# A change to a kernel

A Trainium2 kernel in raw Bass. Each change is traced through the code before it is run; then its result is given, and at the end why.

## The inputs

From the reference program:

~~~python
kernel_name = 'mk_conv_preact_d2_conv_nhwc768_r4_aff2fd'
~~~

The reference program's inputs, by name, type and shape:

~~~text
x: float32 [1, 16, 16, 192]
L0_conv_wq: float32 [192, 192]
L0_conv_bq: float32 [192]
L0_conv_wk: float32 [192, 192]
L0_conv_bk: float32 [192]
L0_conv_wv: float32 [192, 192]
L0_conv_bv: float32 [192]
L0_conv_wo: float32 [192, 192]
L0_conv_bo: float32 [192]
L0_conv_rel_pos_h: float32 [31, 16]
L0_conv_rel_pos_w: float32 [31, 16]
L1_conv_W_qkv: float32 [576, 192]
L1_conv_b_qkv: float32 [576]
L1_conv_A_q: float32 [4, 192]
L1_conv_B_q: float32 [192, 4]
L1_conv_A_v: float32 [4, 192]
L1_conv_B_v: float32 [192, 4]
L1_conv_rel_h: float32 [31, 16]
L1_conv_rel_w: float32 [31, 16]
L1_conv_W_proj: float32 [192, 192]
L1_conv_b_proj: float32 [192]
~~~

## The kernel

This version passes the check below.

~~~python
from contextlib import ExitStack
import concourse.bass as bass
from concourse import mybir
F32 = mybir.dt.float32
F32R = mybir.dt.float32r
ALU = mybir.AluOpType
ACT = mybir.ActivationFunctionType
AX = mybir.AxisListType
LAYERS = 2
P = 128
HW = 16
T = HW * HW
TT = T // P
C = 192
CH = 96
NC = C // CH
NH = 12
D = C // NH
G4 = 4
NG = NH // G4
PAIRS = NH // 2
GROUP = C // 32
R = 2 * HW - 1
RANK = 4
EPS = 1e-5
SCALE = [float(D) ** 0.5, float(D) ** -0.5]
LORA_SCALE = 1.0 / RANK
VW = 32
def attention_layers(nc, x, w_in0, w_out0, w_in1, w_out1, lora, rel, out):
    ctx = ExitStack()
    with ctx:
        def sb(name, shape, dt=F32):
            return ctx.enter_context(nc.sbuf_tensor(name, shape, dt))
        def sem(name):
            return ctx.enter_context(nc.semaphore(name))
        ident = sb("ident", [P, P])
        ident_r = sb("ident_r", [P, P], F32R)
        busy = sb("busy", [P, P], mybir.dt.bfloat16)
        gavg = sb("gavg", [CH, CH])
        gdev = sb("gdev", [CH, CH])
        warm = sb("warm", [1, 1])
        pow_exp = sb("pow_exp", [CH, NC])
        onehot = sb("onehot", [P, HW, HW])
        head_mask = sb("head_mask", [P, G4])
        pick_q = sb("pick_q", [P, G4, 64], F32R)
        pick_k = sb("pick_k", [P, G4, 64], F32R)
        pick_rh = sb("pick_rh", [P, G4, 64], F32R)
        pick_rl = sb("pick_rl", [P, G4, 64], F32R)
        ones4_raw = sb("ones4_raw", [4, 2, P])
        ones4 = sb("ones4", [4, 2, P], F32R)
        win = [sb(f"win{l}", [CH + 1, NC, 3 * C]) for l in range(LAYERS)]
        wout = [sb(f"wout{l}", [P, 2, C]) for l in range(LAYERS)]
        lora_ab = sb("lora_ab", [RANK, 4, C])
        rel_raw = sb("rel_raw", [P, LAYERS, 2 * R])
        rel_hi = sb("rel_hi", [P, LAYERS, 2 * R], F32R)
        rel_lo = sb("rel_lo", [P, LAYERS, 2 * R], F32R)
        table = [sb(f"table{l}", [P, 2, 2, R, G4], F32R) for l in range(LAYERS)]
        xt = [sb(f"xt{l}", [CH, NC, T]) for l in range(LAYERS)]
        stats = sb("stats", [CH, LAYERS, NC, 6])
        mv = sb("mv", [CH, LAYERS, NC, 2])
        gmean = sb("gmean", [CH, LAYERS, NC])
        ev = sb("ev", [CH, LAYERS, NC])
        vare = sb("vare", [CH, LAYERS, NC])
        rstd = sb("rstd", [CH, LAYERS, NC])
        xn = sb("xn", [CH + 1, NC, T])
        zq = sb("zq", [P, NG, T], F32R)
        zk = sb("zk", [P, NG, T], F32R)
        va = sb("va", [P, TT, NH, VW])
        rr_hi = sb("rr_hi", [P, NG, T], F32R)
        rr_lo = sb("rr_lo", [P, NG, T], F32R)
        qs = sb("qs", [P, NH, T], F32R)
        ks = sb("ks", [P, NH, T], F32R)
        nm = sb("nm", [P, PAIRS, 2, TT])
        nmhl = sb("nmhl", [P, PAIRS, TT, 2, 2], F32R)
        nmt = sb("nmt", [4, PAIRS, T], F32R)
        pt = sb("pt", [P, PAIRS, 2, TT, T])
        ot = sb("ot", [P, NG, T])
        rinv = sb("rinv", [P, NG, TT, G4])
        on = sb("on", [P, TT, C])
        ont = sb("ont", [P, 2, T])
        res = sb("res", [P, TT, C])
        ps = ctx.enter_context(nc.psum_tensor("ps", [P, 8, 512], F32))
        ld_x, ld_rel, ld_lora, stored = (sem(n) for n in ("ld_x", "ld_rel", "ld_lora", "stored"))
        ld_win = [sem(f"ld_win{l}") for l in range(LAYERS)]
        ld_wout = [sem(f"ld_wout{l}") for l in range(LAYERS)]
        zeroed, made_ident, made_gavg, made_ones4, made_ones, made_va = (sem(n) for n in (
            "zeroed", "made_ident", "made_gavg", "made_ones4", "made_ones", "made_va"))
        made_gdev, made_mask, made_pick = (sem(n) for n in ("made_gdev", "made_mask", "made_pick"))
        pick_zero, made_keys, made_ident_r, made_busy = (sem(n) for n in (
            "pick_zero", "made_keys", "made_ident_r", "made_busy"))
        (gn_ps, qk_ps, v_ps, rel_ps, k_ps, q_ps, r_ps, s_ps, st_ps, nmt_ps, o_ps, oq_ps, ont_ps,
         y_ps, lora_ps) = (sem(n) for n in (
            "gn_ps", "qk_ps", "v_ps", "rel_ps", "k_ps", "q_ps", "r_ps", "s_ps", "st_ps", "nmt_ps",
            "o_ps", "oq_ps", "ont_ps", "y_ps", "lora_ps"))
        (warmed, xt_sb, relhi_sb, z_hi, rr_hi_sb, moved_act, nmt_sb, p_sb, ont_sb,
         ot_act, res_act) = (sem(n) for n in (
            "warmed", "xt_sb", "relhi_sb", "z_hi", "rr_hi_sb", "moved_act", "nmt_sb", "p_sb",
            "ont_sb", "ot_act", "res_act"))
        (rello_sb, tab_sb, bn, var_sb, ev_sb, mean_sb, xn_sb, z_lo, v_sb, rr_lo_sb, moved_dve,
         max_sb, nm_hi, nm_lo, ot_sb, ri_sb, on_sb, wl_sb, res_dve) = (sem(n) for n in (
            "rello_sb", "tab_sb", "bn", "var_sb", "ev_sb", "mean_sb", "xn_sb", "z_lo", "v_sb",
            "rr_lo_sb", "moved_dve", "max_sb", "nm_hi", "nm_lo", "ot_sb", "ri_sb", "on_sb",
            "wl_sb", "res_dve"))
        rstd_sb = sem("rstd_sb")
        X_BANK = [3, 4]
        GN_BANK, VAR_BANK = 6, [7, 2]
        V_BANK = [3, 0]
        REL_BANK = 4
        K_BANK, Q_BANK, R_BANK = [0, 1, 2], [3, 5, 2], [4, 6, 7]
        S_BANK = [0, 1]
        ST_BANK = [3, 5]
        O_BANK, NM_BANK = [2, 2, 1], 7
        ONT_BANK = [7, 2]
        Y_BANK = 3
        LORA_BANK = [0, 7]
        ACT_MOVES = [("k", 0, 0), ("k", 1, 0), ("k", 1, 1), ("k", 2, 0), ("k", 2, 1),
                     ("q", 0, 0), ("r", 0, 0), ("q", 1, 0), ("q", 1, 1), ("r", 1, 0), ("r", 1, 1),
                     ("r", 2, 0), ("r", 2, 1), ("q", 2, 0), ("q", 2, 1)]
        DVE_MOVES = [("k", 0, 1), ("q", 0, 1), ("r", 0, 1)]
        BUSY_WITH_MAXIMA = [8, 5]
        BUSY_AT_START = 33
        BUSY_BEFORE_MEANS, BUSY_BEFORE_VARIANCE, BUSY_BEFORE_QK = [0, 5], [8, 9], [17, 14]
        ON_ROWS = [P, C - P]
        out_tokens = out.rearrange("b h w c -> (b h w) c").rearrange("(t p) c -> p t c", p=P)
        block = ctx.enter_context(nc.Block())
        @block.sync
        def _(sp):
            sp.dma_start(xt[0][:, :, :], x.rearrange("(k p) t -> p k t", p=CH)).then_inc(ld_x, 16)
            for l, (w_in, w_out) in enumerate(((w_in0, w_out0), (w_in1, w_out1))):
                for ic in range(NC):
                    sp.dma_start(win[l][0:CH, ic, :], w_in[ic * CH:(ic + 1) * CH, :]).then_inc(ld_win[l], 16)
                sp.dma_start(win[l][CH:CH + 1, 0, :], w_in[C:C + 1, :]).then_inc(ld_win[l], 16)
                if l == 0:
                    sp.dma_start(rel_raw[:, :, :], rel).then_inc(ld_rel, 16)
                    sp.dma_start(lora_ab[:, :, :], lora).then_inc(ld_lora, 16)
                sp.dma_start(wout[l][:, 0, :], w_out[0:P, :]).then_inc(ld_wout[l], 16)
                sp.dma_start(wout[l][0:C - P, 1, :], w_out[P:C, :]).then_inc(ld_wout[l], 16)
                sp.dma_start(wout[l][C - P:C - P + 1, 1, :], w_out[C:C + 1, :]).then_inc(ld_wout[l], 16)
            sp.wait_ge(res_act, 1)
            sp.wait_ge(res_dve, 1)
            sp.dma_start(out_tokens, res[:, :, :]).then_inc(stored, 16)
            sp.wait_ge(stored, 16)
        def rel_src(which, half):
            v = ps[0:64, REL_BANK + 2 * which + half, 0:8 * NG * HW]
            if which == 0:
                return v.rearrange("p (h g w) -> p g h w", g=NG, w=HW)
            return v.rearrange("p (w g h) -> p g h w", g=NG, h=HW)
        def rel_dst(tile, which, half):
            v = tile[64 * which:64 * which + 64, :, :].rearrange("p g (h w) -> p g h w", w=HW)
            return v[:, :, 8 * half:8 * half + 8, :] if which == 0 else v[:, :, :, 8 * half:8 * half + 8]
        def chunk_rows(which, g):
            m = 64 * (g + NG * which)
            return ps[m % P:m % P + 64, m // P, 0:T]
        def move_args(l, move):
            kind, g, odd = move
            bank, tile, r, done = {"k": (K_BANK, ks, 0, k_ps), "q": (Q_BANK, qs, 0, q_ps),
                                   "r": (R_BANK, qs, 64, r_ps)}[kind]
            return (tile[r:r + 64, G4 * g + odd:G4 * g + odd + 3:2, :],
                    ps[64 * odd:64 * odd + 64, bank[g], :].rearrange("p (u t) -> p u t", t=T),
                    done, NG * l + g + 1)
        @block.gpsimd
        def _(pool):
            def inverse_deviation(l):
                pool.wait_ge(var_sb, l + 1)
                pool.tensor_tensor(rstd[:, l, :], vare[:, l, :], pow_exp[:, :],
                                   ALU.pow).then_inc(rstd_sb, 1)
            pool.memset(ident[:, :], 0.0).then_inc(zeroed, 1)
            pool.wait_ge(zeroed, 1)
            pool.affine_select(out=ident[:, :], in_=ident[:, :], compare_op=ALU.not_equal, fill=1.0,
                               base=0, pattern=[[-1, P]], channel_multiplier=1).then_inc(made_ident, 1)
            pool.memset(gavg[:, :], 1.0 / GROUP).then_inc(zeroed, 1)
            pool.wait_ge(zeroed, 2)
            gv = gavg[:, :].rearrange("p (g k) -> p g k", k=GROUP)
            pool.affine_select(out=gv, in_=gv, compare_op=ALU.is_ge, fill=0.0, base=0,
                               pattern=[[-GROUP, CH // GROUP], [0, GROUP]],
                               channel_multiplier=1).then_inc(zeroed, 1)
            pool.wait_ge(zeroed, 3)
            pool.affine_select(out=gv, in_=gv, compare_op=ALU.is_ge, fill=0.0, base=GROUP - 1,
                               pattern=[[GROUP, CH // GROUP], [0, GROUP]],
                               channel_multiplier=-1).then_inc(made_gavg, 1)
            pool.memset(pow_exp[:, :], -0.5).then_inc(zeroed, 1)
            pool.memset(onehot[:, :, :], 0.0).then_inc(zeroed, 1)
            for n, steps in enumerate(([-1, 0], [0, -1], [-1, 0], [0, -1])):
                pool.wait_ge(zeroed, 5 + n)
                pool.affine_select(out=onehot[:, :, :], in_=onehot[:, :, :], compare_op=ALU.not_equal,
                                   fill=1.0, base=-(64 + D * n), pattern=[[s_, HW] for s_ in steps],
                                   channel_multiplier=1).then_inc(zeroed, 1)
            inverse_deviation(0)
            pool.memset(va[:, :, :, D:VW], 0.0).then_inc(zeroed, 1)
            pool.memset(ones4_raw[:, :, :], 1.0).then_inc(zeroed, 1)
            pool.wait_ge(zeroed, 11)
            pool.memset(va[:, :, :, D:D + 1], 1.0).then_inc(made_va, 1)
            pool.affine_select(out=ones4_raw[:, :, :], in_=ones4_raw[:, :, :],
                               compare_op=ALU.is_ge, fill=0.0, base=0, pattern=[[-2, 2], [0, P]],
                               channel_multiplier=1).then_inc(zeroed, 1)
            pool.wait_ge(zeroed, 12)
            pool.affine_select(out=ones4[:, :, :], in_=ones4_raw[:, :, :],
                               compare_op=ALU.is_ge, fill=0.0, base=1, pattern=[[2, 2], [0, P]],
                               channel_multiplier=-1).then_inc(made_ones4, 1)
            inverse_deviation(1)
        @block.scalar
        def _(act):
            def copy(dst, src, scale=1.0):
                return act.activation(dst, src, ACT.Copy, scale=scale)
            def layer_input():
                for ic in range(NC):
                    act.wait_ge(bn, 4 + ic + 1)
                    copy(xt[1][:, ic, :], ps[0:CH, X_BANK[ic], 0:T]).then_inc(xt_sb, 1)
            act.activation(warm[:, :], nc.const_aps.scalar_like(0.0, warm[:, :]), ACT.Exp).then_inc(warmed, 1)
            act.wait_ge(made_ident, 1)
            by_head = ident[:, :].rearrange("p (s j c) -> p j s c", s=2, j=G4)
            by_pos = ident[:, :].rearrange("p (k j) -> p j k", j=G4)
            copy(ident_r[:, :], ident[:, :]).then_inc(made_ident_r, 1)
            for n in range(2):
                copy(pick_k[:, :, :].rearrange("p j (s r c) -> p r j s c", s=2, r=2)[:, n],
                     by_head).then_inc(made_pick, 1)
            act.wait_ge(ld_rel, 16)
            for l in range(LAYERS):
                copy(rel_hi[:, l, :], rel_raw[:, l, :], scale=1.0 / SCALE[l]).then_inc(relhi_sb, 1)
            for n in range(2):
                copy(pick_q[:, :, :].rearrange("p j (r s c) -> p r j s c", s=2, r=2)[:, n],
                     by_head).then_inc(made_pick, 1)
            copy(pick_rh[:, :, 0:32], by_pos).then_inc(made_pick, 1)
            copy(pick_rl[:, :, 32:64], by_pos).then_inc(made_pick, 1)
            def key_onehots(n):
                act.wait_ge(zeroed, 9)
                copy(ks[64:P, 3 * n:3 * n + 3, :], onehot[64:P, :, :].rearrange("p a b -> p (a b)")
                     .unsqueeze(1).to_broadcast([64, 3, T])).then_inc(made_keys, 1)
            def move(l, n):
                dst, src, done, count = move_args(l, ACT_MOVES[n])
                act.wait_ge(done, count)
                copy(dst, src).then_inc(moved_act, 1)
            def max_rows(l, p):
                act.wait_ge(nmt_ps, PAIRS * l + p + 1)
                copy(nmt[:, p, :], ps[0:4, NM_BANK, 0:T]).then_inc(nmt_sb, 1)
            def probabilities(l, p):
                act.wait_ge(st_ps, PAIRS * l + p + 1)
                act.activation(pt[:, p, :, :, :].rearrange("p a k t -> p a (k t)"),
                               ps[:, ST_BANK[p % 2]:ST_BANK[p % 2] + 2, :], ACT.Exp,
                               scale=SCALE[l]).then_inc(p_sb, 1)
            for l in range(LAYERS):
                if l == 0:
                    for n in range(3):
                        key_onehots(n)
                else:
                    layer_input()
                for which in range(2):
                    for g in range(NG):
                        act.wait_ge(qk_ps, 3 * l + (64 * (g + NG * which)) // P + 1)
                        copy((zq, zk)[which][0:64, g, :], chunk_rows(which, g)).then_inc(z_hi, 1)
                    if l == 0 and which == 1:
                        key_onehots(3)
                for which in range(2):
                    for half in range(2):
                        act.wait_ge(rel_ps, 4 * l + 2 * which + half + 1)
                        copy(rel_dst(rr_hi, which, half), rel_src(which, half)).then_inc(rr_hi_sb, 1)
                    if which == 0:
                        for n in range(3):
                            move(l, n)
                for n in range(3, 13):
                    move(l, n)
                max_rows(l, 0)
                for n in range(13, 15):
                    move(l, n)
                for p in range(PAIRS):
                    probabilities(l, p)
                    if p == 0:
                        max_rows(l, 1)
                    if p + 2 < PAIRS:
                        max_rows(l, p + 2)
                for n, r0 in ((2, 0), (3, 64)):
                    act.wait_ge(o_ps, 4 * l + n + 1)
                    copy(ot[r0:r0 + 64, 2, :], ps[r0:r0 + 64, O_BANK[2], 0:T]).then_inc(ot_act, 1)
                for kc in range(2):
                    act.wait_ge(ont_ps, 2 * l + kc + 1)
                    copy(ont[0:ON_ROWS[kc], kc, :],
                         ps[0:ON_ROWS[kc], ONT_BANK[kc], 0:T]).then_inc(ont_sb, 1)
            act.wait_ge(y_ps, NC + 1)
            copy(res[:, 0, :], ps[:, Y_BANK, 0:C]).then_inc(res_act, 1)
        @block.vector
        def _(dve):
            dve.memset(busy[:, :], 0.0).then_inc(made_busy, 1)
            dve.memset(xn[CH:CH + 1, 0, :], 1.0).then_inc(made_ones, 1)
            dve.memset(ont[C - P:C - P + 1, 1, :], 1.0).then_inc(made_ones, 1)
            dve.memset(pick_rh[:, :, 32:64].bitcast(F32), 0.0).then_inc(pick_zero, 1)
            dve.memset(pick_rl[:, :, 0:32].bitcast(F32), 0.0).then_inc(pick_zero, 1)
            dve.wait_ge(made_ident, 1)
            dve.tensor_reduce(head_mask[:, :], ident[:, :].rearrange("p (s j c) -> p j s c", s=2, j=G4),
                              AX.XY, ALU.add).then_inc(made_mask, 1)
            dve.wait_ge(made_gavg, 1)
            dve.tensor_tensor(gdev[:, :], ident[0:CH, 0:CH], gavg[:, :], ALU.subtract).then_inc(made_gdev, 1)
            def move(l, n):
                dst, src, done, count = move_args(l, DVE_MOVES[n])
                dve.wait_ge(done, count)
                dve.tensor_copy(dst, src).then_inc(moved_dve, 1)
            def normalise(l, g):
                dve.wait_ge(oq_ps, NG * l + g + 1)
                q = ps[:, O_BANK[g], T:2 * T].rearrange("p (t j d) -> p t j d", t=TT, j=G4)
                dve.reciprocal(rinv[:, g, :, :], q[:, :, :, D]).then_inc(ri_sb, 1)
                dve.wait_ge(ri_sb, NG * l + g + 1)
                dve.tensor_tensor(
                    on[:, :, 64 * g:64 * g + 64].rearrange("p t (j d) -> p t j d", d=D), q[:, :, :, 0:D],
                    rinv[:, g, :, :].unsqueeze(3).to_broadcast([P, TT, G4, D]), ALU.mult).then_inc(on_sb, 1)
            def maxima(l, p):
                for a in range(2):
                    dve.wait_ge(s_ps, NH * l + 2 * p + a + 1)
                    dve.tensor_reduce(nm[:, p, a, :], ps[:, S_BANK[a], :].rearrange("p (t k) -> p t k", k=T),
                                      AX.X, ALU.max, negate=True).then_inc(max_sb, 1)
                by_tile = nm[:, p, :, :].rearrange("p a t -> p t a")
                dve.wait_ge(max_sb, NH * l + 2 * p + 2)
                dve.tensor_copy(nmhl[:, p, :, :, 0], by_tile).then_inc(nm_hi, 1)
                dve.wait_ge(nm_hi, PAIRS * l + p + 1)
                dve.tensor_tensor(nmhl[:, p, :, :, 1], by_tile, nmhl[:, p, :, :, 0].bitcast(F32),
                                  ALU.subtract).then_inc(nm_lo, 1)
            def out_columns(l, g):
                dve.wait_ge(o_ps, 4 * l + g + 1)
                dve.tensor_copy(ot[:, g, :], ps[:, O_BANK[g], 0:T]).then_inc(ot_sb, 1)
            def values(l, t):
                dve.wait_ge(v_ps, TT * l + t + 1)
                dve.tensor_copy(va[:, t, :, 0:D], ps[:, V_BANK[t], 0:C].rearrange("p (h d) -> p h d", d=D)
                                ).then_inc(v_sb, 1)
            def lora(s):
                dve.wait_ge(ld_win[1], 48)
                dve.wait_ge(lora_ps, s + 1)
                cols = win[1][0:CH, :, 2 * s * C:(2 * s + 1) * C]
                dve.scalar_tensor_tensor(
                    out=cols, in0=ps[0:CH, LORA_BANK[s], 0:2 * C].rearrange("p (k n) -> p k n", k=NC),
                    scalar=LORA_SCALE, in1=cols, op0=ALU.mult, op1=ALU.add).then_inc(wl_sb, 1)
            for l in range(LAYERS):
                for ic in range(NC):
                    if l == 0:
                        dve.wait_ge(ld_x, 16)
                        source = xt[0][:, ic, :]
                    else:
                        dve.wait_ge(y_ps, ic + 1)
                        source = ps[0:CH, X_BANK[ic], 0:T]
                    dve.bn_stats(stats[:, l, ic, :], source).then_inc(bn, 1)
                for ic in range(NC):
                    dve.wait_ge(bn, 4 * l + ic + 1)
                    dve.bn_aggr(mv[:, l, ic, :], stats[:, l, ic, :]).then_inc(bn, 1)
                dve.wait_ge(bn, 4 * l + 4)
                dve.wait_ge(gn_ps, 2 * l + 1)
                for ic in range(NC):
                    dev = ps[0:CH, GN_BANK, 2 + ic:3 + ic]
                    dve.scalar_tensor_tensor(out=ev[:, l, ic:ic + 1], in0=dev, scalar=dev,
                                             in1=mv[:, l, ic, 1:2],
                                             op0=ALU.mult, op1=ALU.add).then_inc(ev_sb, 1)
                dve.tensor_copy(gmean[:, l, :], ps[0:CH, GN_BANK, 0:2]).then_inc(mean_sb, 1)
                dve.wait_ge(gn_ps, 2 * l + 2)
                dve.tensor_scalar(vare[:, l, :], ps[0:CH, VAR_BANK[l], 0:2], EPS, None,
                                  ALU.add).then_inc(var_sb, 1)
                dve.wait_ge(mean_sb, l + 1)
                if l == 1:
                    lora(0)
                    dve.wait_ge(xt_sb, NC)
                dve.wait_ge(rstd_sb, l + 1)
                for ic in range(NC):
                    dve.tensor_scalar(xn[0:CH, ic, :], xt[l][:, ic, :], gmean[:, l, ic:ic + 1],
                                      rstd[:, l, ic:ic + 1], ALU.subtract, ALU.mult).then_inc(xn_sb, 1)
                if l == 1:
                    lora(1)
                if l == 0:
                    dve.wait_ge(relhi_sb, LAYERS)
                    for k in range(LAYERS):
                        dve.scalar_tensor_tensor(out=rel_lo[:, k, :], in0=rel_raw[:, k, :],
                                                 scalar=1.0 / SCALE[k], in1=rel_hi[:, k, :].bitcast(F32),
                                                 op0=ALU.mult, op1=ALU.subtract).then_inc(rello_sb, 1)
                    dve.wait_ge(made_mask, 1)
                    for k in range(LAYERS):
                        dve.wait_ge(rello_sb, k + 1)
                        for part, half in enumerate((rel_hi, rel_lo)):
                            dve.tensor_tensor(
                                table[k][:, part, :, :, :].rearrange("p s r j -> p (s r) j"),
                                half[:, k, :].bitcast(F32).unsqueeze(2).to_broadcast([P, 2 * R, G4]),
                                head_mask[:, :].unsqueeze(1).to_broadcast([P, 2 * R, G4]),
                                ALU.mult).then_inc(tab_sb, 1)
                for which in range(2):
                    for g in range(NG):
                        z = (zq, zk)[which]
                        dve.wait_ge(z_hi, 6 * l + NG * which + g + 1)
                        dve.tensor_tensor(z[64:P, g, :], chunk_rows(which, g), z[0:64, g, :].bitcast(F32),
                                          ALU.subtract).then_inc(z_lo, 1)
                values(l, 0)
                for which in range(2):
                    for half in range(2):
                        n = 4 * l + 2 * which + half + 1
                        dve.wait_ge(rr_hi_sb, n)
                        dve.tensor_tensor(rel_dst(rr_lo, which, half), rel_src(which, half),
                                          rel_dst(rr_hi, which, half).bitcast(F32),
                                          ALU.subtract).then_inc(rr_lo_sb, 1)
                    if which == 0:
                        move(l, 0)
                move(l, 1)
                values(l, 1)
                move(l, 2)
                for p in range(PAIRS):
                    maxima(l, p)
                out_columns(l, 0)
                normalise(l, 0)
                out_columns(l, 1)
                normalise(l, 1)
                normalise(l, 2)
            dve.wait_ge(y_ps, NC + 2)
            dve.tensor_copy(res[:, 1, :], ps[:, Y_BANK + 1, 0:C]).then_inc(res_dve, 1)
        @block.tensor
        def _(pe):
            mm = pe.matmul
            def keep_busy(n, bank=5):
                for _ in range(n):
                    mm(ps[:, bank, 0:P], busy[:, :], busy[:, :], start=True, stop=True)
            pe.wait_ge(made_busy, 1)
            keep_busy(BUSY_AT_START)
            def group_means(l):
                pe.wait_ge(bn, 4 * l + 4)
                pe.wait_ge(made_gavg, 1)
                pe.wait_ge(made_gdev, 1)
                mm(ps[0:CH, GN_BANK, 0:2], gavg[:, :], mv[:, l, :, 0], start=True, stop=True)
                mm(ps[0:CH, GN_BANK, 2:4], gdev[:, :], mv[:, l, :, 0], start=True,
                   stop=True).then_inc(gn_ps, 1)
            def group_variance(l):
                pe.wait_ge(ev_sb, 2 * l + 2)
                mm(ps[0:CH, VAR_BANK[l], 0:2], gavg[:, :], ev[:, l, :], start=True,
                   stop=True).then_inc(gn_ps, 1)
            def moved(l, *moves):
                for engine_moves, signal in ((ACT_MOVES, moved_act), (DVE_MOVES, moved_dve)):
                    last = max((engine_moves.index(m) + 1 for m in moves if m in engine_moves), default=0)
                    if last:
                        pe.wait_ge(signal, len(engine_moves) * l + last)
            def both(kind, g):
                return (kind, g, 0), (kind, g, 1)
            def key_rows(l, g):
                if g == 0:
                    pe.wait_ge(made_pick, 2)
                    pe.wait_ge(z_lo, 6 * l + 6)
                for u in range(2):
                    last = mm(ps[:, K_BANK[g], u * T:(u + 1) * T],
                              pick_k[:, 2 * u:2 * u + 2, :].rearrange("p j n -> p (j n)"), zk[:, g, :],
                              start=True, stop=True)
                last.then_inc(k_ps, 1)
            def query_rows(l, g):
                if g == 0:
                    pe.wait_ge(made_pick, 6)
                    pe.wait_ge(v_sb, TT * l + 1)
                elif g == 1:
                    pe.wait_ge(rr_lo_sb, 4 * l + 4)
                else:
                    moved(l, *both("k", 2))
                for u in range(2):
                    last = mm(ps[:, Q_BANK[g], u * T:(u + 1) * T],
                              pick_q[:, 2 * u:2 * u + 2, :].rearrange("p j n -> p (j n)"), zq[:, g, :],
                              start=True, stop=True)
                last.then_inc(q_ps, 1)
            def relative_rows(l, g):
                pe.wait_ge(pick_zero, 2)
                if g > 0:
                    pe.wait_ge(rr_lo_sb, 4 * l + 4)
                else:
                    pe.wait_ge(rr_lo_sb, 4 * l + 1)
                for part, (pick, rr, split) in enumerate(((pick_rh, rr_hi, rr_hi_sb), (pick_rl, rr_lo, rr_lo_sb))):
                    pe.wait_ge(split, 4 * l + 4)
                    for u in range(2):
                        last = mm(ps[:, R_BANK[g], u * T:(u + 1) * T],
                                  pick[:, 2 * u:2 * u + 2, :].rearrange("p j n -> p (j n)"), rr[:, g, :],
                                  start=(part == 0 and u == 0), stop=(part == 1), skip_group_check=True)
                last.then_inc(r_ps, 1)
            def scores(l, p, heads=(0, 1)):
                if p == 0 and 0 in heads:
                    pe.wait_ge(made_keys, 4)
                    moved(l, *(m for g in range(NG) for m in both("k", g)))
                    pe.wait_ge(v_sb, TT * l + 2)
                moved(l, *both("q", p // 2), *both("r", p // 2))
                for a in heads:
                    if p >= 1:
                        pe.wait_ge(max_sb, NH * l + 2 * p + a - 1)
                    for t in range(TT):
                        last = mm(ps[:, S_BANK[a], t * T:(t + 1) * T],
                                  qs[:, 2 * p + a, t * P:(t + 1) * P], ks[:, 2 * p + a, :],
                                  start=True, stop=True)
                    last.then_inc(s_ps, 1)
            def scores_t(l, p):
                if p == 0:
                    moved(l, *both("q", 0), *both("r", 0))
                elif p == 1:
                    moved(l, *both("q", 1), *both("r", 1))
                else:
                    pe.wait_ge(p_sb, PAIRS * l + p - 1)
                for a in range(2):
                    for t in range(TT):
                        mm(ps[:, ST_BANK[p % 2] + a, t * T:(t + 1) * T],
                           ks[:, 2 * p + a, t * P:(t + 1) * P], qs[:, 2 * p + a, :],
                           start=(t == 0), stop=False, skip_group_check=True)
            def turn_max(l, p):
                if p == 0:
                    pe.wait_ge(made_ident_r, 1)
                    moved(l, *both("r", 2))
                else:
                    pe.wait_ge(nmt_sb, PAIRS * l + p)
                pe.wait_ge(nm_lo, PAIRS * l + p + 1)
                for t in range(TT):
                    last = mm(ps[0:4, NM_BANK, t * P:(t + 1) * P],
                              nmhl[:, p, t, :, :].rearrange("p a s -> p (a s)"), ident_r[:, :],
                              start=True, stop=True)
                last.then_inc(nmt_ps, 1)
            def add_max(l, p):
                if l == 0 and p == 0:
                    pe.wait_ge(made_ones4, 1)
                pe.wait_ge(nmt_sb, PAIRS * l + p + 1)
                for a in range(2):
                    for t in range(TT):
                        last = mm(ps[:, ST_BANK[p % 2] + a, t * T:(t + 1) * T], ones4[:, a, :], nmt[:, p, :],
                                  start=False, stop=True, skip_group_check=True)
                last.then_inc(st_ps, 1)
            def probs_v(l, n):
                g, heads = ((0, (0, 1, 2, 3)), (1, (0, 1, 2, 3)), (2, (0, 1)), (2, (2, 3)))[n]
                if n == 0:
                    moved(l, *both("q", 2))
                    pe.wait_ge(v_sb, TT * l + 2)
                    pe.wait_ge(made_va, 1)
                elif n == 1:
                    pe.wait_ge(on_sb, NG * l + 1)
                elif n == 2:
                    pe.wait_ge(max_sb, NH * l + NH)
                pe.wait_ge(p_sb, PAIRS * l + (2, 4, 5, 6)[n])
                for t in range(TT):
                    for j in heads:
                        last = mm(ps[32 * j:32 * j + 32, O_BANK[g], 0:T], va[:, t, G4 * g + j, :],
                                  pt[:, 2 * g + j // 2, j % 2, t, :], start=(t == 0), stop=(t == TT - 1))
                last.then_inc(o_ps, 1)
            def turn_out(l, g):
                if g < 2:
                    pe.wait_ge(ot_sb, 2 * l + g + 1)
                else:
                    pe.wait_ge(ot_act, 2 * l + 2)
                for t in range(TT):
                    last = pe.transpose(ps[:, O_BANK[g], T + t * P:T + (t + 1) * P],
                                        ot[:, g, t * P:(t + 1) * P], ident[:, :])
                last.then_inc(oq_ps, 1)
            def turn_on(l, kc):
                pe.wait_ge(on_sb, NG * l + 2 + kc)
                for t in range(TT):
                    last = pe.transpose(ps[0:ON_ROWS[kc], ONT_BANK[kc], t * P:(t + 1) * P],
                                        on[:, t, kc * P:kc * P + ON_ROWS[kc]], ident[:, :])
                last.then_inc(ont_ps, 1)
            def residual(l, m):
                pe.wait_ge(p_sb, PAIRS * l + PAIRS - 1)
                if l == 0:
                    mm(ps[0:CH, Y_BANK + m, 0:T], ident[0:CH, 0:CH], xt[0][:, m, :], start=True,
                       stop=False, skip_group_check=True)
                else:
                    pe.wait_ge(xt_sb, NC)
                    for ic in range(NC):
                        mm(ps[:, Y_BANK + m, ic * CH:(ic + 1) * CH], xt[1][:, ic, m * P:(m + 1) * P],
                           ident[0:CH, 0:CH], start=(ic == 0), stop=False, is_transpose=True,
                           skip_group_check=True)
            def output_product(l, kc, m):
                k = ON_ROWS[kc] + kc
                if l == 0:
                    return mm(ps[0:CH, Y_BANK + m, 0:T], wout[0][0:k, kc, m * CH:(m + 1) * CH],
                              ont[0:k, kc, :], start=False, stop=(kc == 1), skip_group_check=True)
                return mm(ps[:, Y_BANK + m, 0:C], ont[0:k, kc, m * P:(m + 1) * P],
                          wout[1][0:k, kc, :], start=False, stop=(kc == 1), skip_group_check=True)
            def lora_columns(s):
                pe.wait_ge(ld_lora, 16)
                for ic in range(NC):
                    last = mm(ps[0:CH, LORA_BANK[s], ic * C:(ic + 1) * C],
                              lora_ab[:, s, ic * CH:(ic + 1) * CH], lora_ab[:, 2 + s, :],
                              start=True, stop=True)
                last.then_inc(lora_ps, 1)
            def values(l, t):
                if t == 1:
                    moved(l, *both("k", 0))
                for ic in range(NC):
                    rows = CH + 1 - ic
                    last = mm(ps[:, V_BANK[t], 0:C], xn[0:rows, ic, t * P:(t + 1) * P],
                              win[l][0:rows, ic, 2 * C:3 * C], start=(ic == 0), stop=(ic == 1))
                last.then_inc(v_ps, 1)
            for l in range(LAYERS):
                if l == 1:
                    lora_columns(0)
                keep_busy(BUSY_BEFORE_MEANS[l])
                group_means(l)
                keep_busy(BUSY_BEFORE_VARIANCE[l])
                group_variance(l)
                if l == 1:
                    lora_columns(1)
                keep_busy(BUSY_BEFORE_QK[l])
                pe.wait_ge(xn_sb, 2 * l + 1)
                pe.wait_ge(made_ones, 2)
                pe.wait_ge(ld_win[l], 48)
                if l == 1:
                    pe.wait_ge(wl_sb, 1)
                for ic, m in ((0, 0), (0, 1), (1, 0), (1, 1), (0, 2), (1, 2)):
                    if (ic, m) == (1, 0):
                        pe.wait_ge(xn_sb, 2 * l + 2)
                    rows = CH + 1 - ic
                    last = mm(ps[:, m, 0:T], win[l][0:rows, ic, m * P:(m + 1) * P], xn[0:rows, ic, :],
                              start=(ic == 0), stop=(ic == 1))
                    if ic == 1:
                        last.then_inc(qk_ps, 1)
                if l == 1:
                    pe.wait_ge(wl_sb, 2)
                values(l, 0)
                if l == 0:
                    pe.wait_ge(tab_sb, 4)
                pe.wait_ge(z_lo, 6 * l + NG)
                for which in range(2):
                    for i in range(HW):
                        if which == 0:
                            moving = zq[:, :, i * HW:(i + 1) * HW]
                        else:
                            moving = zq[:, :, :].rearrange("p g (h w) -> p g h w", w=HW)[:, :, :, i]
                        b, c = REL_BANK + 2 * which + i // 8, (i % 8) * NG * HW
                        for part in range(2):
                            last = mm(ps[0:64, b, c:c + NG * HW],
                                      table[l][:, part, which, HW - 1 - i:2 * HW - 1 - i, :].rearrange(
                                          "p r j -> p (r j)"), moving, start=(part == 0), stop=(part == 1))
                        if i % 8 == 7:
                            last.then_inc(rel_ps, 1)
                    if which == 0:
                        key_rows(l, 0)
                        key_rows(l, 1)
                key_rows(l, 2)
                query_rows(l, 0)
                values(l, 1)
                relative_rows(l, 0)
                query_rows(l, 1)
                relative_rows(l, 1)
                relative_rows(l, 2)
                query_rows(l, 2)
                scores(l, 0)
                scores_t(l, 0)
                scores(l, 1)
                scores_t(l, 1)
                turn_max(l, 0)
                scores(l, 2)
                add_max(l, 0)
                turn_max(l, 1)
                moved(l, *both("q", 2))
                keep_busy(BUSY_WITH_MAXIMA[0], bank=O_BANK[0])
                for p in range(PAIRS):
                    if 0 < p and p + 1 < PAIRS:
                        scores_t(l, p + 1)
                    if p + 3 < PAIRS:
                        scores(l, p + 3)
                    if p == 0:
                        keep_busy(BUSY_WITH_MAXIMA[1], bank=O_BANK[0])
                    if p + 2 < PAIRS:
                        turn_max(l, p + 2)
                    if p + 1 < PAIRS:
                        add_max(l, p + 1)
                    if p in (2, 4):
                        probs_v(l, p // 2 - 1)
                    if p == 5:
                        probs_v(l, 2)
                    if p in (3, 5):
                        turn_out(l, (p - 3) // 2)
                probs_v(l, 3)
                residual(l, 0)
                turn_out(l, 2)
                turn_on(l, 0)
                residual(l, 1)
                turn_on(l, 1)
                pe.wait_ge(ld_wout[l], 48)
                pe.wait_ge(ont_sb, 2 * l + 1)
                for m in range(2):
                    output_product(l, 0, m)
                pe.wait_ge(ont_sb, 2 * l + 2)
                for m in range(2):
                    output_product(l, 1, m).then_inc(y_ps, 1)
def kernel(**inputs):
    import numpy as _np
    import concourse.bacc as _bacc
    from concourse import mybir as _mybir
    from concourse.bass_utils import run_bass_kernel_spmd as _run
    nc = _bacc.Bacc("TRN2", target_bir_lowering=False, num_devices=1)
    w = {name: _np.asarray(a) for name, a in inputs.items()}
    def with_bias(row, weights, bias):
        return _np.insert(weights, row, bias, axis=0)
    def columns(rel):
        return _np.tile(rel[::-1].T, (P // D, 1))
    packed = {
        "x": w["x"].reshape(T, C).T,
        "w_in0": with_bias(C, _np.concatenate([w[f"L0_conv_w{n}"] for n in "qkv"], axis=1),
                           _np.concatenate([w[f"L0_conv_b{n}"] for n in "qkv"])),
        "w_out0": with_bias(C, w["L0_conv_wo"], w["L0_conv_bo"]),
        "w_in1": with_bias(C, w["L1_conv_W_qkv"].T, w["L1_conv_b_qkv"]),
        "w_out1": with_bias(C, w["L1_conv_W_proj"].T, w["L1_conv_b_proj"]),
        "lora": _np.stack([w["L1_conv_A_q"], w["L1_conv_A_v"], w["L1_conv_B_q"].T, w["L1_conv_B_v"].T], axis=1),
        "rel": _np.concatenate([columns(w[n]) for n in ("L0_conv_rel_pos_h", "L0_conv_rel_pos_w",
                                                        "L1_conv_rel_h", "L1_conv_rel_w")], axis=1)
        .reshape(P, LAYERS, 2 * R),
    }
    arrays, args = {}, []
    for name, a in packed.items():
        a = _np.ascontiguousarray(a)
        arrays[f"in_{name}_dram"] = a
        args.append(nc.dram_tensor(f"in_{name}_dram", a.shape, _mybir.dt.from_np(a.dtype), kind="ExternalInput").ap())
    args.append(nc.dram_tensor("out_0_dram", (1, HW, HW, C), F32, kind="ExternalOutput").ap())
    attention_layers(nc, *args)
    r = _run(nc, [arrays], core_ids=[0])
    return r.results[0]["out_0_dram"]
~~~

## The check

Each version is built for the chip and then run in the instruction-level simulator with its race detector on. The run must end, and the outputs must be finite and agree with the reference within bounds. A version can fail by a data race, a semaphore race, a deadlock, NaN or inf, wrong values, a read of memory that it has not written, or a refusal by the build. The simulator fills memory that was never written with NaN and refuses most reads of bytes that still belong to an earlier tile.

## Change 1, to the kernel above

~~~diff
--- before.py
+++ after.py
@@ -46,8 +46,8 @@
         pick_k = sb("pick_k", [P, G4, 64], F32R)
         pick_rh = sb("pick_rh", [P, G4, 64], F32R)
         pick_rl = sb("pick_rl", [P, G4, 64], F32R)
-        ones4_raw = sb("ones4_raw", [4, 2, P])
-        ones4 = sb("ones4", [4, 2, P], F32R)
+        ones4_raw = sb("ones4_raw", [P, 2, P])
+        ones4 = sb("ones4", [P, 2, P], F32R)
         win = [sb(f"win{l}", [CH + 1, NC, 3 * C]) for l in range(LAYERS)]
         wout = [sb(f"wout{l}", [P, 2, C]) for l in range(LAYERS)]
         lora_ab = sb("lora_ab", [RANK, 4, C])
@@ -72,7 +72,7 @@
         ks = sb("ks", [P, NH, T], F32R)
         nm = sb("nm", [P, PAIRS, 2, TT])
         nmhl = sb("nmhl", [P, PAIRS, TT, 2, 2], F32R)
-        nmt = sb("nmt", [4, PAIRS, T], F32R)
+        nmt = sb("nmt", [P, PAIRS, T], F32R)
         pt = sb("pt", [P, PAIRS, 2, TT, T])
         ot = sb("ot", [P, NG, T])
         rinv = sb("rinv", [P, NG, TT, G4])
@@ -102,6 +102,7 @@
             "rr_lo_sb", "moved_dve", "max_sb", "nm_hi", "nm_lo", "ot_sb", "ri_sb", "on_sb",
             "wl_sb", "res_dve"))
         rstd_sb = sem("rstd_sb")
+        nmt_zero = sem("nmt_zero")
         X_BANK = [3, 4]
         GN_BANK, VAR_BANK = 6, [7, 2]
         V_BANK = [3, 0]
@@ -197,7 +198,18 @@
             pool.affine_select(out=ones4[:, :, :], in_=ones4_raw[:, :, :],
                                compare_op=ALU.is_ge, fill=0.0, base=1, pattern=[[2, 2], [0, P]],
                                channel_multiplier=-1).then_inc(made_ones4, 1)
+            def split_maxima(l, p):
+                by_tile = nm[:, p, :, :].rearrange("p a t -> p t a")
+                pool.wait_ge(max_sb, NH * l + 2 * p + 2)
+                pool.tensor_copy(nmhl[:, p, :, :, 0], by_tile).then_inc(nm_hi, 1)
+                pool.wait_ge(nm_hi, PAIRS * l + p + 1)
+                pool.tensor_tensor(nmhl[:, p, :, :, 1], by_tile, nmhl[:, p, :, :, 0].bitcast(F32),
+                                   ALU.subtract).then_inc(nm_lo, 1)
+            for p in range(PAIRS):
+                split_maxima(0, p)
             inverse_deviation(1)
+            for p in range(PAIRS):
+                split_maxima(1, p)
         @block.scalar
         def _(act):
             def copy(dst, src, scale=1.0):
@@ -231,8 +243,10 @@
                 act.wait_ge(done, count)
                 copy(dst, src).then_inc(moved_act, 1)
             def max_rows(l, p):
+                if l == 0 and p == 0:
+                    act.wait_ge(nmt_zero, 1)
                 act.wait_ge(nmt_ps, PAIRS * l + p + 1)
-                copy(nmt[:, p, :], ps[0:4, NM_BANK, 0:T]).then_inc(nmt_sb, 1)
+                copy(nmt[0:4, p, :], ps[0:4, NM_BANK, 0:T]).then_inc(nmt_sb, 1)
             def probabilities(l, p):
                 act.wait_ge(st_ps, PAIRS * l + p + 1)
                 act.activation(pt[:, p, :, :, :].rearrange("p a k t -> p a (k t)"),
@@ -268,9 +282,8 @@
                         max_rows(l, 1)
                     if p + 2 < PAIRS:
                         max_rows(l, p + 2)
-                for n, r0 in ((2, 0), (3, 64)):
-                    act.wait_ge(o_ps, 4 * l + n + 1)
-                    copy(ot[r0:r0 + 64, 2, :], ps[r0:r0 + 64, O_BANK[2], 0:T]).then_inc(ot_act, 1)
+                act.wait_ge(o_ps, NG * l + 3)
+                copy(ot[:, 2, 0:P], ps[:, O_BANK[2], 0:P]).then_inc(ot_act, 1)
                 for kc in range(2):
                     act.wait_ge(ont_ps, 2 * l + kc + 1)
                     copy(ont[0:ON_ROWS[kc], kc, :],
@@ -284,6 +297,7 @@
             dve.memset(ont[C - P:C - P + 1, 1, :], 1.0).then_inc(made_ones, 1)
             dve.memset(pick_rh[:, :, 32:64].bitcast(F32), 0.0).then_inc(pick_zero, 1)
             dve.memset(pick_rl[:, :, 0:32].bitcast(F32), 0.0).then_inc(pick_zero, 1)
+            dve.memset(nmt[:, :, :].bitcast(F32), 0.0).then_inc(nmt_zero, 1)
             dve.wait_ge(made_ident, 1)
             dve.tensor_reduce(head_mask[:, :], ident[:, :].rearrange("p (s j c) -> p j s c", s=2, j=G4),
                               AX.XY, ALU.add).then_inc(made_mask, 1)
@@ -306,15 +320,10 @@
                     dve.wait_ge(s_ps, NH * l + 2 * p + a + 1)
                     dve.tensor_reduce(nm[:, p, a, :], ps[:, S_BANK[a], :].rearrange("p (t k) -> p t k", k=T),
                                       AX.X, ALU.max, negate=True).then_inc(max_sb, 1)
-                by_tile = nm[:, p, :, :].rearrange("p a t -> p t a")
-                dve.wait_ge(max_sb, NH * l + 2 * p + 2)
-                dve.tensor_copy(nmhl[:, p, :, :, 0], by_tile).then_inc(nm_hi, 1)
-                dve.wait_ge(nm_hi, PAIRS * l + p + 1)
-                dve.tensor_tensor(nmhl[:, p, :, :, 1], by_tile, nmhl[:, p, :, :, 0].bitcast(F32),
-                                  ALU.subtract).then_inc(nm_lo, 1)
             def out_columns(l, g):
-                dve.wait_ge(o_ps, 4 * l + g + 1)
-                dve.tensor_copy(ot[:, g, :], ps[:, O_BANK[g], 0:T]).then_inc(ot_sb, 1)
+                t0 = P if g == 2 else 0
+                dve.wait_ge(o_ps, NG * l + g + 1)
+                dve.tensor_copy(ot[:, g, t0:T], ps[:, O_BANK[g], t0:T]).then_inc(ot_sb, 1)
             def values(l, t):
                 dve.wait_ge(v_ps, TT * l + t + 1)
                 dve.tensor_copy(va[:, t, :, 0:D], ps[:, V_BANK[t], 0:C].rearrange("p (h d) -> p h d", d=D)
@@ -399,6 +408,7 @@
                 normalise(l, 0)
                 out_columns(l, 1)
                 normalise(l, 1)
+                out_columns(l, 2)
                 normalise(l, 2)
             dve.wait_ge(y_ps, NC + 2)
             dve.tensor_copy(res[:, 1, :], ps[:, Y_BANK + 1, 0:C]).then_inc(res_dve, 1)
@@ -506,31 +516,29 @@
                     pe.wait_ge(made_ones4, 1)
                 pe.wait_ge(nmt_sb, PAIRS * l + p + 1)
                 for a in range(2):
-                    for t in range(TT):
-                        last = mm(ps[:, ST_BANK[p % 2] + a, t * T:(t + 1) * T], ones4[:, a, :], nmt[:, p, :],
-                                  start=False, stop=True, skip_group_check=True)
+                    last = mm(ps[:, ST_BANK[p % 2] + a, :].rearrange("k (t q) -> k t q", q=T), ones4[:, a, :],
+                              nmt[:, p, :].unsqueeze(1).to_broadcast([P, TT, T]),
+                              start=False, stop=True, skip_group_check=True)
                 last.then_inc(st_ps, 1)
-            def probs_v(l, n):
-                g, heads = ((0, (0, 1, 2, 3)), (1, (0, 1, 2, 3)), (2, (0, 1)), (2, (2, 3)))[n]
-                if n == 0:
+            def probs_v(l, g):
+                if g == 0:
                     moved(l, *both("q", 2))
                     pe.wait_ge(v_sb, TT * l + 2)
                     pe.wait_ge(made_va, 1)
-                elif n == 1:
+                elif g == 1:
                     pe.wait_ge(on_sb, NG * l + 1)
-                elif n == 2:
+                else:
                     pe.wait_ge(max_sb, NH * l + NH)
-                pe.wait_ge(p_sb, PAIRS * l + (2, 4, 5, 6)[n])
+                pe.wait_ge(p_sb, PAIRS * l + 2 * g + 2)
                 for t in range(TT):
-                    for j in heads:
+                    for j in range(G4):
                         last = mm(ps[32 * j:32 * j + 32, O_BANK[g], 0:T], va[:, t, G4 * g + j, :],
                                   pt[:, 2 * g + j // 2, j % 2, t, :], start=(t == 0), stop=(t == TT - 1))
                 last.then_inc(o_ps, 1)
             def turn_out(l, g):
-                if g < 2:
-                    pe.wait_ge(ot_sb, 2 * l + g + 1)
-                else:
-                    pe.wait_ge(ot_act, 2 * l + 2)
+                pe.wait_ge(ot_sb, NG * l + g + 1)
+                if g == 2:
+                    pe.wait_ge(ot_act, l + 1)
                 for t in range(TT):
                     last = pe.transpose(ps[:, O_BANK[g], T + t * P:T + (t + 1) * P],
                                         ot[:, g, t * P:(t + 1) * P], ident[:, :])
@@ -650,11 +658,9 @@
                         add_max(l, p + 1)
                     if p in (2, 4):
                         probs_v(l, p // 2 - 1)
-                    if p == 5:
-                        probs_v(l, 2)
                     if p in (3, 5):
                         turn_out(l, (p - 3) // 2)
-                probs_v(l, 3)
+                probs_v(l, 2)
                 residual(l, 0)
                 turn_out(l, 2)
                 turn_on(l, 0)
~~~

### Trace

1. The diff, in order.
 - `ones4_raw`, `ones4` and `nmt` grow from 4 partitions to P; their free sizes are unchanged.
 - A semaphore `nmt_zero` is added.
 - Pool gains `split_maxima`, six calls on each side of `inverse_deviation(1)`, touching `nm`, `nmhl`, `max_sb`, `nm_hi`, `nm_lo`.
 - ACT `max_rows` waits on `nmt_zero` once and writes `nmt[0:4, ...]`.
 - ACT's two 64-row copies of `ot[..., 2, :]` become one copy of columns 0:P on all rows.
 - DVE gains a memset of `nmt`, loses the split of the maxima, and `out_columns` accepts g=2 with columns P:T.
 - PE `add_max` uses one 512-column matmul per a, with a broadcast moving operand.
 - `probs_v` has three calls per layer instead of four; `turn_out` has new counts on `ot_sb` and `ot_act`.

2. Contents of `ones4`. Pool's memset and both selects cover `[:, :, :]`, now 128 rows. The first select keeps p - 2a >= 0 and the second keeps 1 - p + 2a >= 0, so a=0 leaves ones at p=0,1 and a=1 at p=2,3. Rows 4 to 127 are written with zeros. The chain `zeroed` 11, 12, then `made_ones4` is unchanged. The operand is defined and correct.

3. Rows 4 to 127 of `nmt`: who writes them before PE reads `nmt[:, p, :]`? DVE's `dve.memset(nmt[:, :, :].bitcast(F32), 0.0).then_inc(nmt_zero, 1)` does. ACT waits for `nmt_zero` >= 1 before its first copy into rows 0:4, and PE waits for `nmt_sb` >= 1, which that copy increments. The memset therefore precedes both ACT's overwrite and PE's read. Layer 1 writes rows 0:4 only, so the zeros stay. The memset precedes every blocking DVE wait, so `nmt_zero` cannot hang.

4. The new matmul shape. The output is a bank viewed as [128, 2, 256], exactly 512 fp32 or 2 KiB: one bank. The moving operand is [128, 2, 256] with step 0 on the middle dim, 512 columns, at the limit of one matmul. Both stationary and moving are F32R with K=128. `start=False` adds to the bank after `scores_t` opened it with `start=(t == 0)`; that group wrote both column halves, so every element accumulates. The value added equals the old one. The Trainium skill does not bar a step of 0 on the moving operand. Nothing here yields a wrong number.

5. The split on Pool. Its operands, `nm` and `nmhl`, are in SBUF, so the ban on PSUM does not apply. Trips for layer 0:
 - p=0 waits for `max_sb` >= 2, writes the high half, waits for `nm_hi` >= 1, then writes the low half and increments `nm_lo`.
 - p=3 waits for `max_sb` >= 8 and `nm_hi` >= 4.
 - p=5 waits for 12 and 6.
 For layer 1, p=0 waits for 14 and 7. Each semaphore now has a single incrementing engine: DVE for `max_sb`, Pool for `nm_hi` and `nm_lo`. The wait on `nm_hi` stands between Pool's dependent instructions, and each Q7 core reads its own partitions anyway.

6. Does Pool's new order deadlock? `inverse_deviation(1)` now follows six splits of layer 0. Those need DVE's `maxima(0, p)`, which need `s_ps` from layer 0 only. Layer 1's `var_sb` >= 2 comes later still. There is no cycle.

7. Reuse of `nm` and `nmhl` in layer 1. DVE rewrites `nm[:, p]` after `s_ps` of layer 1. PE produced that after waiting for `nm_lo` of layer 0 in `turn_max`, so Pool's layer-0 reads are over. Pool rewrites `nmhl[:, p]` after `max_sb` of layer 1, downstream of PE's layer-0 `turn_max`; matmuls complete in program order. Ordered. Within a layer, `scores(l, p)` waits for `max_sb` >= 12l + 2p + a - 1, the reduction of the bank's former contents, which does not depend on the removed DVE waits.

8. New counts. `o_ps` rises three times per layer: layer 0 gives 1, 2, 3 and layer 1 gives 4, 5, 6, matching `NG * l + g + 1` and `NG * l + 3`. `ot_sb` rises three times per layer and `turn_out` waits for 3l + g + 1. `ot_act` rises once and the wait is l + 1. `probs_v(l, 2)` waits for `p_sb` >= 6l + 6, all six pairs, and for `max_sb` >= 12l + 12 before it writes bank 1. No count is out of step.

9. The halves of group 2. ACT runs
 `act.wait_ge(o_ps, NG * l + 3)` then `copy(ot[:, 2, 0:P], ps[:, O_BANK[2], 0:P])`.
 DVE runs `dve.wait_ge(o_ps, NG * l + g + 1)` with g=2, the same value, then reads `ps[:, O_BANK[g], P:T]`. `O_BANK[2]` is bank 1 and both cover partitions 0 to 127. The SBUF destinations are disjoint, and so are the PSUM columns. Is disjointness enough? The Trainium skill's page on PSUM says that two engines on one bank and quadrant at once collide even when both only read and even when columns differ; ScalarE read against VectorE read is named.

10. Does anything order these two reads? ACT's earlier instruction is `probabilities(l, 5)`. DVE's is `normalise(l, 1)`, which waits for `oq_ps` >= 3l + 2, produced by `turn_out(l, 1)` before `probs_v(l, 2)`. After that both engines sit at `o_ps` >= 3 (6 in layer 1), or DVE arrives shortly later. No semaphore from one reaches the other before its copy: `ot_act` and `ot_sb` are waited for only by PE. The reads are unordered, and both can be released by the last matmul's increment.

11. How do the untouched lines treat this pairing? The `move` split gives ACT rows 0:64 and DVE rows 64:128 for k, q and r of group 0, distinct quadrants. `z_lo` on DVE waits for `z_hi` before reading the same `chunk_rows`, while ACT's next chunk lies in another quadrant pair or bank. `rr_lo` waits for `rr_hi_sb`. `layer_input` on ACT waits for `bn` after DVE's read of `X_BANK`. Those lines separate the engines by quadrant, bank or semaphore; the new pair has none of these.

12. Later uses are in order: `turn_out(l, 2)` writes bank 1 only after both `ot_sb` and `ot_act`, and `turn_on` keeps its waits on `on_sb`.

13. Weighing. The operand, count, ordering and deadlock suspicions close. What remains is ACT and DVE reading bank 1, all four quadrants, released by one semaphore value, in both layers. Layer 0 meets it first. The doubt is whether the check's detector counts two reads of disjoint columns as a bank conflict; the hardware rule does. The forecast is a data race in the form of a PSUM bank conflict.

Verdict before the run: it fails with a data race (chance of passing: 32 in 100).

### Result

The version failed with a data race.

~~~text
PsumBankConflict: PSUM bank conflict (core 0): Activation READ(ps) and the earlier DVE READ(ps) both use PSUM bank 1, partitions 0-31, and nothing orders them: the earlier instruction is DVE instruction #58 and engine Activation is only synchronized with DVE instructions through #55.
Prior Instruction I-457 : DVE TensorCopy wait:S[o_ps]>=3 out=[dt.float32@ot_set+640:[[768, 128], [1, 128]]] in=[dt.float32@ps_set+640:[[4096, 128], [1, 128]]]  update:S[ot_sb]++1
Current Instruction I-258 : ACT Activation wait:S[o_ps]>=3 out=[dt.float32@ot_set+512:[[768, 128], [1, 128]]] in=[dt.float32@ps_set+512:[[4096, 128], [1, 128]], 0, 1, 0] func=ActivationFunctionType.Copy  update:S[ot_act]++1
~~~

## Trying a fix

Steps 9 and 10 found this: DVE instruction #58 (I-457) and ACT's I-258 both read bank 1 at `o_ps` >= 3, while Activation is synchronized with DVE only through #55. The repair needs one edge between the copies; an ACT wait on `ot_sb` keeps the column split.

~~~diff
--- before.py
+++ after.py
@@ -284,4 +284,5 @@
                         max_rows(l, p + 2)
                 act.wait_ge(o_ps, NG * l + 3)
+                act.wait_ge(ot_sb, NG * l + 3)
                 copy(ot[:, 2, 0:P], ps[:, O_BANK[2], 0:P]).then_inc(ot_act, 1)
                 for kc in range(2):
~~~

DVE's third increment of `ot_sb` per layer comes from its bank 1 copy, so counts 3 and 6 put ACT's read after it. That copy needs only `o_ps`, hence no cycle; PE still waits for both copies before `turn_out(l, 2)` writes bank 1. Later `ot_sb` increments follow the counted ones on DVE. The remaining risk is a fault behind this message, in the tail of layer 0 or in layer 1; the recounted semaphores make it small. Chance of passing: 92 in 100.

The patched version passed the check.

The run confirms that a wait of ACT on `ot_sb` >= 3 and 6 removes the bank conflict; the patched version was not run on a chip. The patch cures the fault and gives up the overlap of the two copies. Splitting by rows 0:64 and 64:128 would keep it. The forecast's "needs only `o_ps`" is too narrow: DVE first passes `oq_ps` in `normalise(l, 1)`, from a `turn_out` that precedes `probs_v(l, 2)`, so no cycle forms.

## Why change 1 failed

The deciding rule, from the Trainium skill's PSUM page, is that two engines conflict by bank and quadrant, even when both read and the columns are disjoint. Before the change both copies of group 2 stood on ACT, one after the other in its queue.

A chip would be exposed: the same page reports `PSUM_COLLISION` and wrong data for overlapping ScalarE and VectorE reads. This kernel on a chip: not run.

The trace in hindsight. The forecast was right, and steps 9 and 10 decided it. The recounted waits hold: Pool at 2, 8 and 12 in layer 0 and at 14 and 7 for the first trip of layer 1; three `o_ps` increments a layer. The result settles step 13's open doubt: the checker does count two reads of disjoint columns as a bank conflict. The patched version keeps step 4's matmul with a step of 0 on the moving operand, so the build and simulator accept it.

To carry over. When a PSUM evacuation is split between ScalarE and VectorE, check that the halves lie in different banks or 32-partition quadrants, or that a semaphore orders them; disjoint columns of one bank do not separate even two reads.
